# A change to a kernel

A Trainium2 kernel in raw Bass. Each change is traced through the code before it is run; then its result is given, and at the end why.

## The inputs

From the reference program:

~~~python
kernel_name = 'mk_xattn_ffn_d2_seqx_r8_913b9a'
~~~

The reference program's inputs, by name, type and shape:

~~~text
x: float32 [2, 256, 128]
ctx_1024: float32 [2, 512, 128]
mask_SxS2_ik0: int32 [256, 512]
L0_xattn_w_q: float32 [128, 128]
L0_xattn_b_q: float32 [128]
L0_xattn_w_k: float32 [128, 128]
L0_xattn_b_k: float32 [128]
L0_xattn_w_v: float32 [128, 128]
L0_xattn_b_v: float32 [128]
L0_xattn_w_out: float32 [128, 128]
L0_xattn_b_out: float32 [128]
L0_ffn_gate_w: float32 [16, 128]
L0_ffn_gate_bias: float32 [16]
L0_ffn_w1: float32 [16, 96, 128]
L0_ffn_w2: float32 [16, 128, 96]
L0_ffn_w3: float32 [16, 96, 128]
L0_ffn_ws1: float32 [96, 128]
L0_ffn_ws2: float32 [128, 96]
L0_ffn_ws3: float32 [96, 128]
L1_xattn_Wq: float32 [128, 128]
L1_xattn_bq: float32 [128]
L1_xattn_Wk: float32 [128, 128]
L1_xattn_bk: float32 [128]
L1_xattn_Wv: float32 [128, 128]
L1_xattn_bv: float32 [128]
L1_xattn_Wo: float32 [128, 128]
L1_xattn_bo: float32 [128]
L1_xattn_ln_g: float32 [128]
L1_xattn_ln_b: float32 [128]
L1_ffn_gate_w: float32 [128, 8]
L1_ffn_w1: float32 [8, 128, 256]
L1_ffn_b1: float32 [8, 256]
L1_ffn_ln1_g: float32 [8, 256]
L1_ffn_ln1_b: float32 [8, 256]
L1_ffn_w2: float32 [8, 256, 128]
L1_ffn_b2: float32 [8, 128]
L1_ffn_ln_g: float32 [128]
L1_ffn_ln_b: float32 [128]
~~~

## The kernel

This version passes the check below. Parts that the changes do not touch are left out, as marked.

~~~python
from contextlib import ExitStack
import numpy as np
import concourse.bass as bass
from concourse import mybir
F32, BF16, I32 = mybir.dt.float32, mybir.dt.bfloat16, mybir.dt.int32
ALU = mybir.AluOpType
ACT = mybir.ActivationFunctionType
AX = mybir.AxisListType
B, S, S2, D = 2, 256, 512, 128
H, DK = 16, 8
QT, KT = S // 128, S2 // 128
PARTS = 3
STACK = PARTS * PARTS * DK
PAD_ROW, MAX_ROW = 64, 96
MG = 2
ROWS_K = MAX_ROW + MG * PARTS
E0, I0 = 16, 96
T0 = E0 * I0 // 128
# ... lines 19 to 22 left out
VW = 32
# ... lines 24 to 32 left out
HEADS = B * H
# ... lines 34 to 37 left out
def attention_ffn_kernel(nc, x, ctxT, mask, maskT, attn_w, cols, rows, gate_bias, ties, ident,
                         gate0, gate1, wg0, wu0, wd0, wsd0, select0, wu1, bu1, wd1, bd1, out):
    ctx = ExitStack()
    with ctx:
        def sb(name, shape, dt=F32):
            return ctx.enter_context(nc.sbuf_tensor(name, shape, dt))
        def sem(name):
            return ctx.enter_context(nc.semaphore(name))
# ... lines 46 to 54 left out
        experts_w = sb("experts_w", [128, 2 * (T0 * 128 + I0) + T0 * D])
        early = sb("early", [128, 4 * (2 * S2 + PARTS * S2 // 2)])
        shared_area = sb("shared_area", [128, T0 * 128])
        aw = sb("aw", [128, 2, 4, 128])
        W_K, W_Q, W_V, W_O = 0, 1, 2, 3
# ... lines 60 to 70 left out
        wd0_sb = experts_w[:, 2 * up_cols:2 * up_cols + T0 * D].rearrange("p (t d) -> p t d", t=T0)
        wsd0_sb = sb("wsd0_sb", [I0, D])
        sel_f = shared_area[0:PARTS * E0, :].rearrange("p (t r) -> p t r", t=T0)
# ... lines 74 to 78 left out
        sel = sb("sel", [PARTS * E0, T0, 128], BF16)
# ... lines 80 to 94 left out
        k_stack = sb("k_stack", [ROWS_K, B, H, S2], BF16)
        q_stack = sb("q_stack", [ROWS_K, B, H, S], BF16)
        v_ext = [sb(f"v_ext{l}", [128, B * KT, H * (DK + 1) + VW - DK - 1]) for l in range(2)]
        v_heads = [v[:, :, 0:H * (DK + 1)].rearrange("p t (h c) -> p t h c", h=H) for v in v_ext]
        row_max = sb("row_max", [128, 2, QT, MG])
        max_rest = sb("max_rest", [128, QT, MG])
        max_part = sb("max_part", [128, 2, QT, 128], BF16)
        pick = sb("pick", [ROWS_K, MG])
        signs = sb("signs", [ROWS_K, MG, 2], BF16)
# ... lines 104 to 111 left out
        res = [[x_sb[:, b] for b in range(B)]] + [
            [sb(f"res{s}{b}", [128, QT, D])[:] for b in range(B)] for s in range(1, 3)]
        res.append(res[1])
        res_bias = {s: [sb(f"res_bias{s}{b}", [128, QT, D]) for b in range(B)] for s in (0, 3)}
        res_bias[2] = res_bias[0]
        norm = {n: [sb(f"norm_{n}{b}", [128, QT, D]) for b in range(B)] for n in ("a0", "f0", "f1")}
        norm["a1n"], norm["a1"], norm["out"] = norm["a0"], norm["f0"], norm["f0"]
# ... lines 119 to 122 left out
        xT = {n: [sb(f"xT_{n}{b}", [128, S]) for b in range(B)] for n in ("a0", "f0")}
        xT["a1n"], xT["f1"] = xT["a0"], xT["f0"]
# ... lines 125 to 137 left out
        c_part = sb("c_part", [128, QT, PARTS, E0], BF16)
        c_rest = sb("c_rest", [128, QT, E0])
        c_rows = [sb(f"c_rows{b}", [PARTS * E0, S], BF16) for b in range(B)]
        cT1 = [sb(f"cT1{b}", [E1, S]) for b in range(B)]
# ... lines 142 to 148 stand in the diff
        st1 = sb("st1", [128, 4, 6])
        mv1 = sb("mv1", [128, 2, 4, 2])
        ve1 = sb("ve1", [128, 4])
        minus_mean = sb("minus_mean", [128, 4])
# ... lines 153 to 156 left out
        bank = ctx.enter_context(nc.psum_tensor("bank", [128, 8, 512], F32))
        MISC, OUT = 7, 6
        ld = {n: sem(f"ld_{n}") for n in ("ctx0", "ctx1", "x", "aw0", "aw1", "col", "row", "ident", "mask_q", "mask_k",
                                          "router", "wg0", "wu0", "wd0", "sel", "wu1", "bu1", "wd1")}
# ... lines 161 to 187 left out
        v_copied = [sem(f"v_copied{i}") for i in range(2 * B)]
        v_ready = [sem(f"v_ready{i}") for i in range(2 * B)]
        misc_ready = sem("misc_ready")
        misc_free = sem("misc_free")
# ... lines 192 to 197 stand in the diff
        pv_done = sem("pv_done")
        o_copied = sem("o_copied")
        att_done = sem("att_done")
        attT_done = sem("attT_done")
# ... lines 202 to 213 left out
        c_spread = sem("c_spread")
        tie_ready = sem("tie_ready")
        hid0_ready = sem("hid0_ready")
# ... lines 217 to 227 left out
        dve_step = sem("dve_step")
        pool_step = sem("pool_step")
        block = ctx.enter_context(nc.Block())
        use = {}
# ... lines 232 to 241 stand in the diff
            def misc(name):
                if use:
                    pe.wait_ge(misc_free, len(use))
                use[name] = len(use) + 1
            def k_projection(i):
                l, b = divmod(i, B)
                pe.wait_ge(ld[f"ctx{b}"], 16)
                pe.wait_ge(ld[f"aw{l}"], 16)
                mm(bank[:, i, :], aw[:, l, W_K, :], ctxT_sb[:, b, :], start=True, stop=True).then_inc(k_proj, 1)
            def v_projection(i, at):
                l, b = divmod(i, B)
                pe.wait_ge(ld[f"ctx{b}"], 16)
                pe.wait_ge(ld[f"aw{l}"], 16)
                if at == 3:
                    pe.wait_ge(k_evacuated, 4)
                for t in range(KT):
                    last = mm(bank[:, at, t * D:(t + 1) * D], ctxT_sb[:, b, t * 128:(t + 1) * 128],
                              aw[:, l, W_V, :], start=True, stop=True)
                last.then_inc(v_proj, 1)
            def transpose_tokens(n, b):
# ... lines 262 to 264 left out
                misc(f"xT_{n}{b}")
                for t in range(QT):
                    last = pe.transpose(bank[:, MISC, t * 128:(t + 1) * 128], norm[n][b][:, t, :], idf[:, :])
                last.then_inc(misc_ready, 1)
            def q_projection(l, b):
                n = ("a0", "a1n")[l]
                pe.wait_ge(xT_ready[n], b + 1)
                misc(f"q{l}{b}")
                mm(bank[:, MISC, 0:S], aw[:, l, W_Q, :], xT[n][b][:, :], start=True, stop=True).then_inc(misc_ready, 1)
            def score_rows(n, qt):
                l, b, h = n // HEADS, n % HEADS // H, n % H
                if n == 0 and qt == 0:
                    pe.wait_ge(first_stacked, 16 * (PARTS + 1))
                    pe.wait_ge(k_evacuated, 2)
                if n == HG and qt == 0:
                    pe.wait_ge(second_stacked, 16 * (PARTS + 1))
                if n == 2 * HG and qt == 0:
                    pe.wait_ge(k_stacked[0], 16 * PARTS)
                    pe.wait_ge(q_stacked[0], 16)
# ... lines 284 to 289 stand in the diff
                   k_stack[0:STACK, b, h, :], start=True, stop=True).then_inc(for_max, 1)
            def keep_busy(at, count):
                for _ in range(count):
                    mm(bank[:, at, :], idb[:, :], k_part[0][:, 0, :], start=True, stop=True)
            def max_transpose(g):
# ... lines 295 to 305 stand in the diff
                    if n % MG == 0:
                        pe.wait_ge(max_copied, n // MG + 1)
                    if n == 0:
# ... lines 309 to 317 left out
                    if n == HEADS:
                        pe.wait_ge(hid0_ready, B * PAIRS0)
                    if n >= 2:
                        pe.wait_ge(exp_done, n - 1)
                at = 2 + 2 * (n % 2)
                if l == 0:
                    mm(bank[:, at + kts[0] // 2, :], idb[:, :],
                       bias_k[:, kts[0]:kts[0] + 2, :].rearrange("p t q -> p (t q)"), start=True, stop=False)
                for kt in kts:
                    o = bank[:, at + kt // 2, kt % 2 * S:(kt % 2 + 1) * S]
                    last = mm(o, k_stack[:, b, h, kt * 128:(kt + 1) * 128], q_stack[:, b, h, :],
                              start=(l == 1), stop=(l == 1 or kt == kts[-1]))
                if kts[-1] == KT - 1:
                    last.then_inc(scores_ready, 1)
            def values(g, pair):
# ... lines 333 to 343 left out
                for kt in range(2 * pair, 2 * pair + 2):
                    for j in range(HG):
                        h = g % NG * HG + j
                        last = mm(bank[VW * j:VW * (j + 1), OUT, 0:S], v_ext[l][:, b * KT + kt, h * (DK + 1):h * (DK + 1) + VW],
                                  probs[:, (g * HG + j) % (2 * HG), kt * S:(kt + 1) * S],
                                  start=(kt == 0), stop=(kt == KT - 1))
                if pair == 1:
                    last.then_inc(pv_done, 1)
            def o_transpose(g):
                pe.wait_ge(o_copied, g + 1)
                misc(f"o{g}")
                for t in range(QT):
                    last = pe.transpose(bank[:, MISC, t * 128:(t + 1) * 128], o_sb[:, g % 2, t * 128:(t + 1) * 128], idf[:, :])
                last.then_inc(misc_ready, 1)
            def att_transpose(l, b):
                pe.wait_ge(att_done, NG * (l * B + b + 1))
                misc(f"attT{l}{b}")
                for t in range(QT):
                    last = pe.transpose(bank[:, MISC, t * 128:(t + 1) * 128], att[l][b][:, t, :], idf[:, :])
                last.then_inc(misc_ready, 1)
            def out_projection(l, b):
                pe.wait_ge(attT_done, l * B + b + 1)
                misc(f"out{l}{b}")
                for t in range(QT):
                    last = mm(bank[:, MISC, t * D:(t + 1) * D], attT[l][b][:, t * 128:(t + 1) * 128], aw[:, l, W_O, :],
                              start=True, stop=True)
                last.then_inc(misc_ready, 1)
            def gate_logits(l, b):
                n, e, w = (("f0", E0, g0_sb), ("f1", E1, g1_sb))[l]
                pe.wait_ge(xT_ready[n], b + 1)
                pe.wait_ge(ld["router"], 16 * 4)
                misc(f"gate{l}{b}")
                for t in range(QT):
                    last = mm(bank[:, MISC, t * e:(t + 1) * e], xT[n][b][:, t * 128:(t + 1) * 128], w[:, :],
                              start=True, stop=True)
                last.then_inc(misc_ready, 1)
            def combine_transpose(l, b):
                pe.wait_ge(combined[l], b + 1)
                misc(f"c{l}{b}")
                for t in range(QT):
                    if l == 0:
                        o = bank[0:PARTS * E0, MISC, 0:128].bitcast(BF16)
                        last = pe.transpose(o[:, t * 128:(t + 1) * 128], c_part[:, t].rearrange("p a e -> p (a e)"), idb[:, :])
                    else:
                        last = pe.transpose(bank[0:E1, MISC, t * 128:(t + 1) * 128], combine[1][b][:, t, :], idf[:, :])
                last.then_inc(misc_ready, 1)
            def bias_down1(b):
                pe.wait_ge(c_ready[1], b + 1)
                misc(f"b2{b}")
                for t in range(QT):
                    last = mm(bank[:, MISC, t * D:(t + 1) * D], cT1[b][:, t * 128:(t + 1) * 128], bd1_sb[:, :],
# ... lines 395 to 421 stand in the diff
                    mm(bank[0:m, at + j, 0:S], wg0_sb[:, t * 128:t * 128 + m], xT["f0"][b][:, :], start=True, stop=True)
# ... lines 423 to 442 stand in the diff
                if w == 1:
                    pe.wait_ge(exp_done, 2 * HEADS)
                if w == 0:
# ... lines 446 to 449 left out
                for t in range(QT):
# ... lines 451 to 453 left out
                    mm(o, xT["f1"][b][:, t * 128:(t + 1) * 128],
                       wu1_sb[:, 2 * i:2 * i + 2, :].rearrange("p e n -> p (e n)"), start=True, stop=False)
                    last = mm(o, ones_parts[:, 0:128], bu1_rows[:, 2 * i * H1:(2 * i + 2) * H1], start=False, stop=True)
                last.then_inc(up1_ready, 1)
            def transpose1(b, i):
                w = b * (E1 // 2) + i
                for e in range(2):
# ... lines 461 to 464 left out
                    for half in range(2):
                        for t in range(QT):
                            at = half * S + t * 128
                            last = pe.transpose(bank[:, 4 + e, at:at + 128],
                                                hn1[:, w % 2, t, e, half * 128:(half + 1) * 128], idf[:, :])
                        last.then_inc(tr1_ready, 1)
            def down1(b, i):
# ... lines 472 to 477 left out
                for e in range(2):
                    pe.wait_ge(gelu_done, 4 * w + 2 * (e + 1))
                    for t in range(QT):
                        for half in range(2):
                            last = mm(bank[:, OUT, (e * QT + t) * D:(e * QT + t + 1) * D],
                                      hid1[:, w % 2, 2 * e + half, t * 128:(t + 1) * 128],
                                      wd1_sb[:, 2 * (2 * i + e) + half, :], start=(half == 0), stop=(half == 1))
                last.then_inc(down1_done, 1)
            def attention(l, extra):
                for s in range(HEADS + PV_LAG):
                    n, columns = l * HEADS + s, s in head_of_step[l]
                    m = l * HEADS + head_of_step[l].get(s, 0)
                    transposes = s % MG == 1 and 0 <= (s - 3) // MG < HEADS // MG
                    at_once = columns and m == n - MG - 1
# ... lines 492 to 495 left out
                    if transposes and at_once:
                        max_transpose(l * HEADS // MG + (s - 3) // MG)
# ... lines 498 to 503 left out
                    if transposes and not at_once:
                        max_transpose(l * HEADS // MG + (s - 3) // MG)
# ... lines 506 to 511 left out
                    for at, f in extra:
                        if at == s:
# ... lines 514 to 528 left out
            keep_busy(5, 14)
            attention(0, [
                (27, lambda: att_transpose(0, 0)),
# ... lines 532 to 593 stand in the diff
            score_rows(HEADS + 3, 1)
            keep_busy(2, 2)
            attention(1, [
# ... lines 597 to 603 left out
                (36, lambda: combine_transpose(1, 0)),
# ... lines 605 to 622 left out
            combine_transpose(1, 1)
# ... lines 624 to 637 left out
        def _(dve):
# ... lines 639 to 646 left out
            tt, ts, copy = dve.tensor_tensor, dve.tensor_scalar, dve.tensor_copy
# ... lines 648 to 652 left out
            def normalise(n, b, src):
                dve.wait_ge(rstd_ready[n], b + 1)
                for t in range(QT):
                    ins = ts(norm[n][b][:, t, :], src[:, t, :], mean_var[n, b][:, t, 0:1], rstd[n, b][:, t:t + 1],
                             ALU.subtract, ALU.mult)
                    if n in normed:
                        ins.then_inc(normed[n], 1)
                    else:
                        (then if t == QT - 1 else noted)(ins)
            def xT_copy(n, b):
                dve.wait_ge(misc_ready, use[f"xT_{n}{b}"])
                if n == "a1n":
                    then(ts(xT[n][b][:, :], bank[:, MISC, 0:S], col[:, COL_LNG:COL_LNG + 1],
                            col[:, COL_LNB:COL_LNB + 1], ALU.mult, ALU.add))
                else:
                    then(copy(xT[n][b][:, :], bank[:, MISC, 0:S]))
                dve.sem_inc(xT_ready[n], 1)
                dve.sem_inc(misc_free, 1)
            def q_split(l, b):
# ... lines 672 to 675 left out
                dve.wait_ge(misc_ready, use[f"q{l}{b}"])
                then(ts(q_part[b][:, 0, :], bank[:, MISC, 0:S], col[:, c:c + 1], None, ALU.add))
                then(dve.scalar_tensor_tensor(out=q_rest[:, :], in0=bank[:, MISC, 0:S], scalar=col[:, c:c + 1],
                                              in1=q_part[b][:, 0, :], op0=ALU.add, op1=ALU.subtract))
                dve.sem_inc(misc_free, 1)
                then(copy(q_part[b][:, 1, :], q_rest[:, :]))
                tt(q_part[b][:, 2, :], q_rest[:, :], q_part[b][:, 1, :], ALU.subtract).then_inc(q_parts[i], 1)
            def head_max(n, qt):
                dve.wait_ge(for_max, 2 * n + qt + 1)
                g = n // MG
                if g >= 2 and n % MG == 0 and qt == 0:
                    dve.wait_ge(max_parts, g - 1)
                o = row_max[:, g % 2, qt, n % MG:n % MG + 1]
                if 2 * n + qt >= 2:
                    dve.wait_ge(max_done, 2 * n + qt - 1)
                if n == 0:
                    dve.wait_ge(mask_ready, 1)
                if n < HEADS:
                    ins = dve.tensor_tensor_reduce(discard[:, qt, :], bank[:, qt, :], bias_q[:, qt, :], 1.0, LOWEST,
# ... lines 695 to 698 left out
            def divide(g):
                l, b = g // (B * NG), g % (B * NG) // NG
                dve.wait_ge(misc_ready, use[f"o{g}"])
# ... lines 702 to 705 left out
                dve.sem_inc(att_done, 1)
                dve.sem_inc(misc_free, 1)
            def attT_copy(l, b):
                dve.wait_ge(misc_ready, use[f"attT{l}{b}"])
                then(copy(attT[l][b][:, :], bank[:, MISC, 0:S]))
                dve.sem_inc(attT_done, 1)
                dve.sem_inc(misc_free, 1)
            def add_attention(l, b):
                s = 2 * l
                dve.wait_ge(misc_ready, use[f"out{l}{b}"])
                dve.wait_ge(res_bias_ready[s], b + 1)
                r = res[s + 1][b]
                then(tt(r, bank[:, MISC, 0:S].rearrange("p (t d) -> p t d", t=QT), res_bias[s][b][:, :, :], ALU.add))
                dve.sem_inc(misc_free, 1)
                if s + 1 == 3:
                    dve.sem_inc(res_ready[3], 1)
                norm_stats(("f0", "f1")[l], b, r)
            def ranks(values, e, beats_ge, beats_gt):
                mine = values.unsqueeze(3).to_broadcast([128, QT, e, e])
                other = values.unsqueeze(2).to_broadcast([128, QT, e, e])
                ge, gt = beats_ge[:, :, 0:e, 0:e], beats_gt[:, :, 0:e, 0:e]
                noted(tt(ge, other, mine, ALU.is_ge))
                then(tt(gt, other, mine, ALU.is_gt))
                for t in range(QT):
                    ins = tt(ge[:, t], ge[:, t], tie[:, 0:e, 0:e], ALU.mult)
                    (then if t == QT - 1 else noted)(ins)
                for t in range(QT):
                    ins = tt(gt[:, t], gt[:, t], ge[:, t], ALU.max)
                    (then if t == QT - 1 else noted)(ins)
                then(dve.tensor_reduce(r_rank[:, :, 0:e], gt, AX.X, ALU.add))
            def route0(b, part):
                v = r_biased[:, :, :].rearrange("p t (g k) -> p t g k", g=GROUPS0)
                c = combine[0][b]
                if part == 0:
# ... lines 740 to 744 left out
                    for t in range(QT):
                        ins = tt(r_biased[:, t, :], r_score[:, t, :], gbias[:, :], ALU.add)
                        (then if t == QT - 1 else noted)(ins)
                    for i, (op, lo) in enumerate(((ALU.max, 0), (ALU.min, 0), (ALU.max, 2), (ALU.min, 2))):
                        ins = tt(r_pair[:, i], v[:, :, :, lo], v[:, :, :, lo + 1], op)
                        (then if i == 3 else noted)(ins)
                    noted(tt(r_top[:, 0], r_pair[:, 0], r_pair[:, 2], ALU.max))
                    noted(tt(r_top[:, 1], r_pair[:, 0], r_pair[:, 2], ALU.min))
                    then(tt(r_top[:, 2], r_pair[:, 1], r_pair[:, 3], ALU.max))
                    then(tt(r_top[:, 1], r_top[:, 1], r_top[:, 2], ALU.max))
                    then(tt(r_gsum[:, :, :], r_top[:, 0], r_top[:, 1], ALU.add))
                elif part == 1:
                    ranks(r_gsum[:, :, :], GROUPS0, r_ge, r_gt)
                    noted(ts(r_keep[:, :, :], r_rank[:, :, 0:GROUPS0], 2.0, None, ALU.is_lt))
                    then(ts(r_drop[:, :, :], r_rank[:, :, 0:GROUPS0], 2.0, LOWEST, ALU.is_ge, ALU.mult))
                    for t in range(QT):
                        keep = r_keep[:, t, :].unsqueeze(2).to_broadcast([128, GROUPS0, E0 // GROUPS0])
                        ins = tt(v[:, t], v[:, t], keep, ALU.mult)
                        (then if t == QT - 1 else noted)(ins)
                    for t in range(QT):
                        drop = r_drop[:, t, :].unsqueeze(2).to_broadcast([128, GROUPS0, E0 // GROUPS0])
                        ins = tt(v[:, t], v[:, t], drop, ALU.add)
# ... lines 767 to 769 left out
                else:
                    then(dve.scalar_tensor_tensor(out=c[:, :, :], in0=r_rank[:, :, :], scalar=4.0, in1=r_score[:, :, :],
                                                  op0=ALU.is_lt, op1=ALU.mult))
# ... lines 773 to 775 left out
                    for t in range(QT):
                        ins = ts(c[:, t, :], c[:, t, :], r_small[:, 1, t:t + 1], 2.5, ALU.mult, ALU.mult)
                        (then if t == QT - 1 else noted)(ins)
                    then(copy(c_part[:, :, 0, :], c[:, :, :]))
                    then(tt(c_rest[:, :, :], c[:, :, :], c_part[:, :, 0, :], ALU.subtract))
                    then(copy(c_part[:, :, 1, :], c_rest[:, :, :]))
                    tt(c_part[:, :, 2, :], c_rest[:, :, :], c_part[:, :, 1, :], ALU.subtract).then_inc(combined[0], 1)
            def c_copy(l, b):
                dve.wait_ge(misc_ready, use[f"c{l}{b}"])
                if l == 0:
                    then(copy(c_rows[b][:, :], bank[0:PARTS * E0, MISC, 0:128].bitcast(BF16)))
                else:
                    then(copy(cT1[b][:, :], bank[0:E1, MISC, 0:S]))
                dve.sem_inc(c_ready[l], 1)
                dve.sem_inc(misc_free, 1)
            def gate_shift1(b):
                dve.wait_ge(misc_ready, use[f"gate1{b}"])
                src = bank[:, MISC, 0:QT * E1].rearrange("p (t e) -> p t e", t=QT)
                then(dve.tensor_reduce(r_small[:, 0, :], src, AX.X, ALU.max))
                then(tt(r_score[:, :, 0:E1], src, r_small[:, 0, :].unsqueeze(2).to_broadcast([128, QT, E1]), ALU.subtract))
                dve.sem_inc(misc_free, 1)
                dve.sem_inc(gate_in, 1)
            def route1(b, part):
                e = r_exp[:, :, 0:E1]
                if part == 0:
# ... lines 801 to 803 left out
                    then(tt(r_score[:, :, 0:E1], e, r_small[:, 1, :].unsqueeze(2).to_broadcast([128, QT, E1]), ALU.mult))
# ... lines 805 to 807 left out
                then(dve.scalar_tensor_tensor(out=c[:, :, :], in0=r_rank[:, :, 0:E1], scalar=2.0, in1=r_score[:, :, 0:E1],
                                              op0=ALU.is_lt, op1=ALU.mult))
                then(dve.tensor_reduce(r_small[:, 0, :], c[:, :, :], AX.X, ALU.add))
                then(dve.reciprocal(r_small[:, 1, :], r_small[:, 0, :]))
# ... lines 812 to 829 stand in the diff
                    ins = tt(res[2][b][:, t, :], bank[:, OUT, t * D:(t + 1) * D], res[1][b][:, t, :], ALU.add)
                    ins.then_inc(res_ready[2], 1)
                dve.wait_ge(res_ready[2], QT * (b + 1))
                norm_stats("a1", b, res[2][b])
# ... lines 834 to 846 left out
            def normalise1(b, i):
# ... lines 848 to 851 left out
                for e in range(2):
                    ts(hn1[:, w % 2, 0, e, :], bank[:, 2 * (w % 2), e * H1:(e + 1) * H1],
                       mv1[:, w % 2, e, 0:1], rs1[:, w % 2, e:e + 1], ALU.subtract, ALU.mult).then_inc(norm1_done[0], 1)
            def start_acc(b):
                dve.wait_ge(misc_ready, use[f"b2{b}"])
                then(tt(acc[b][:, :, :], bank[:, MISC, 0:S].rearrange("p (t d) -> p t d", t=QT), norm["f1"][b][:, :, :], ALU.add))
                dve.sem_inc(misc_free, 1)
            def accumulate1(b, i):
                w = b * (E1 // 2) + i
                dve.wait_ge(down1_done, w + 1)
                for e in range(2):
# ... lines 863 to 866 left out
                    for t in range(QT):
                        at = (e * QT + t) * D
                        dve.scalar_tensor_tensor(out=acc[b][:, t, :], in0=bank[:, OUT, at:at + D],
                                                 scalar=combine[1][b][:, t, 2 * i + e:2 * i + e + 1], in1=acc[b][:, t, :],
                                                 op0=ALU.mult, op1=ALU.add).then_inc(acc_done, 1)
# ... lines 872 to 874 left out
            def finish(b):
                g = row[:, ROW_NAMES.index("lnf_g"), :]
                o = norm["out"][b]
                dve.wait_ge(var_ready["out"], QT * (b + 1))
                for t in range(QT):
                    ins = dve.scalar_tensor_tensor(out=o[:, t, :], in0=acc[b][:, t, :], scalar=mean_var["out", b][:, t, 0:1],
                                                   in1=g, op0=ALU.subtract, op1=ALU.mult)
# ... lines 882 to 884 left out
                for t in range(QT):
                    dve.scalar_tensor_tensor(out=result[:, b, t, :], in0=o[:, t, :], scalar=rstd["out", b][:, t:t + 1],
                                             in1=res_bias[3][b][:, t, :], op0=ALU.mult, op1=ALU.add).then_inc(stored_ready, 1)
            def attention(l, extra):
                for s in range(HEADS + PV_LAG):
# ... lines 890 to 894 left out
                    for at, f in extra:
                        if at == s - 0.5:
# ... lines 897 to 899 left out
                    for at, f in extra:
                        if at == s:
# ... lines 902 to 907 left out
            def first_k_third():
                dve.wait_ge(k_second, 1)
                tt(k_part[0][:, 2, :], k_rest[0][:, :], k_part[0][:, 1, :], ALU.subtract).then_inc(k_parts[0], 1)
            dve.memset(k_stack[PAD_ROW:MAX_ROW, 0].bitcast(F32), 0.0).then_inc(k_zeroed[0], 1)
# ... lines 912 to 916 left out
            own = idf[MAX_ROW:ROWS_K, MAX_ROW:ROWS_K].rearrange("p (j a) -> p j a", j=MG)
            dve.tensor_reduce(pick[MAX_ROW:ROWS_K, :], own, AX.X, ALU.add).then_inc(picked, 1)
            normalise("a0", 0, x_sb[:, 0])
            dve.wait_ge(picked, 1)
            ts(signs[MAX_ROW:ROWS_K, :, :], pick[MAX_ROW:ROWS_K, :].unsqueeze(2).to_broadcast([ROWS_K - MAX_ROW, MG, 2]),
               -1.0, None, ALU.mult).then_inc(signs_ready, 1)
# ... lines 923 to 925 left out
            normalise("a0", 1, x_sb[:, 1])
# ... lines 927 to 929 left out
            ts(bias_q[:, :, :], mask_q[:, :, :], 0.0, MASKED, ALU.is_equal, ALU.mult).then_inc(mask_ready, 1)
            q_split(0, 1)
            def column_bias():
                dve.wait_ge(ld["mask_k"], 16)
                ts(bias_k[:, :, :], mask_k[:, :, :], 0.0, MASKED, ALU.is_equal, ALU.mult).then_inc(mask_ready, 1)
            attention(0, [
                (2, lambda: column_bias()),
                (27.5, lambda: attT_copy(0, 0)),
                (29, lambda: add_attention(0, 0)),
                (29.5, lambda: normalise("f0", 0, res[1][0])),
                (30.5, lambda: xT_copy("f0", 0)),
# ... lines 941 to 964 stand in the diff
            hidden0(1, 0)
            normalise("a1", 0, res[2][0])
            norm_stats("a1n", 0, norm["a1"][0])
            hidden0(1, 1)
            normalise("a1n", 0, norm["a1"][0])
            xT_copy("a1n", 0)
            q_split(1, 0)
            hidden0(1, 2)
            hidden0(1, 3)
            hidden0(1, 4)
            hidden0(1, 5)
            head_max(HEADS + 0, 0)
# ... lines 977 to 983 stand in the diff
            head_max(HEADS + 3, 1)
            attention(1, [
                (4.5, lambda: add_experts0(1)),
                (6, lambda: normalise("a1", 1, res[2][1])),
                (6, lambda: norm_stats("a1n", 1, norm["a1"][1])),
                (7.5, lambda: normalise("a1n", 1, norm["a1"][1])),
# ... lines 990 to 993 left out
                (30.5, lambda: normalise("f1", 0, res[3][0])),
# ... lines 995 to 998 left out
                (37, lambda: c_copy(1, 0)),
# ... lines 1000 to 1008 left out
            normalise("f1", 1, res[3][1])
# ... lines 1010 to 1023 left out
            c_copy(1, 1)
# ... lines 1025 to 1040 left out
        def _(act):
# ... lines 1042 to 1047 left out
            def k_second_part(i):
                act.wait_ge(k_rest_ready[i], 1)
                act.copy(k_part[i][:, 1, :], k_rest[i][:, :]).then_inc(k_second, 1)
# ... lines 1051 to 1053 left out
            def load_table(k, function):
                act.wait_ge(half_ready, 2)
                act.activation(table[:, k:k + 1], minus_half[:, 0:1], function)
            load_table(0, ACT.Exp)
            act.copy(k_stack[PAD_ROW:MAX_ROW, 1].bitcast(F32),
                     zero[PAD_ROW:MAX_ROW, :].unsqueeze(2).to_broadcast([MAX_ROW - PAD_ROW, H, S2 // 2])).then_inc(k_zeroed[1], 1)
            act.wait_ge(ld["col"], 16)
            def v_copy(i, at):
                l, b = divmod(i, B)
                act.wait_ge(v_proj, i + 1)
                act.wait_ge(v_zeroed[l], 2)
                act.copy(v_heads[l][:, b * KT:(b + 1) * KT, :, 0:DK],
                         bank[:, at, :].rearrange("p (t h d) -> p t h d", t=KT, h=H)).then_inc(v_copied[i], 1)
# ... lines 1067 to 1076 left out
            def k_sign(b, half):
                n = H // 2
                act.wait_ge(signs_ready, 1)
                pair = signs[MAX_ROW:ROWS_K, :, :].rearrange("p j c -> p (j c)").bitcast(F32)
                act.copy(k_stack[MAX_ROW:ROWS_K, b, half * n:(half + 1) * n].rearrange("p (g j) s -> p g (j s)", j=MG).bitcast(F32)
                         .rearrange("p g (j s) -> p g j s", j=MG),
                         pair.unsqueeze(1).unsqueeze(3).to_broadcast([ROWS_K - MAX_ROW, n // MG, MG, S2 // 2]))\
                    .then_inc(k_signed[b], 1)
            k_sign(0, 0)
            k_sign(0, 1)
            def sel_cast():
                act.wait_ge(ld["sel"], 16)
# ... lines 1089 to 1100 stand in the diff
                    act.wait_ge(mask_ready, 2)
                act.wait_ge(scores_ready, n + 1)
                if n >= 2 * HG:
                    act.wait_ge(pv_done, g - 1)
                at = 2 + 2 * (n % 2)
                act.activation(probs[:, n % (2 * HG), :], bank[:, at:at + 2, :].rearrange("p a n -> p (a n)"), ACT.Exp,
                               scale=SCALE).then_inc(exp_done, 1)
            def o_copy(g):
                act.wait_ge(pv_done, g + 1)
                if g >= 2:
                    act.wait_ge(misc_ready, use[f"o{g - 2}"])
                act.copy(o_sb[:, g % 2, :], bank[:, OUT, 0:S]).then_inc(o_copied, 1)
            def gate_exponential(l, b):
                e, src = (E0, bank[:, MISC, 0:QT * E0].rearrange("p (t e) -> p t e", t=QT)) if l == 0 else \
                    (E1, r_score[:, :, 0:E1])
                if l == 0:
                    act.wait_ge(misc_ready, use[f"gate0{b}"])
# ... lines 1118 to 1125 left out
                if l == 0:
                    act.wait_ge(gate_exp[l], b + 1)
                    act.sem_inc(misc_free, 1)
            def attention(l, extra):
                for s in range(HEADS + PV_LAG):
                    if s % MG == 1 and 0 <= (s - 3) // MG < HEADS // MG:
                        max_copy(l * HEADS // MG + (s - 3) // MG)
                    if s in head_of_step[l]:
                        exponentials(l * HEADS + head_of_step[l][s])
                    if s % HG == (PV_LAG - 1) % HG and s >= PV_LAG:
                        o_copy(l * B * NG + (s - PV_LAG) // HG)
# ... lines 1137 to 1157 stand in the diff
                ins.then_inc(silu_done, 1)
            def normalise1(b, i):
                w = b * (E1 // 2) + i
                act.wait_ge(rstd1_ready, w + 1)
# ... lines 1162 to 1179 left out
            attention(0, [
                (5, lambda: k_sign(1, 0)),
                (8, lambda: k_sign(1, 1)),
                (24, lambda: sel_cast()),
                (31, lambda: gate_exponential(0, 0)),
                (37, lambda: load_table(1, ACT.Silu)),
# ... lines 1186 to 1219 stand in the diff
                (32, lambda: gate_exponential(1, 0)),
                (39, lambda: normalise1(0, 0)),
            ])
            gelu1(0, 0)
# ... lines 1224 to 1227 left out
            load_table(5, ACT.Gelu)
# ... lines 1229 to 1240 left out
        def _(pool):
# ... lines 1242 to 1250 left out
            def add_row(s, b, name):
                r = row[:, ROW_NAMES.index(name), :].unsqueeze(1).to_broadcast([128, QT, D])
# ... lines 1253 to 1259 left out
                pool.tensor_tensor(res_bias[s][b][:, :, :], res[s][b], r, ALU.add).then_inc(res_bias_ready[s], 1)
# ... lines 1261 to 1264 left out
            def q_zero(b):
                pool.memset(q_stack[PAD_ROW:MAX_ROW, b].bitcast(F32), 0.0).then_inc(q_zeroed[b], 1)
# ... lines 1267 to 1279 left out
            def v_bias(i):
                l, b = divmod(i, B)
                pool.wait_ge(v_copied[i], 1)
                pool.wait_ge(ld["row"], 16)
                v = v_heads[l][:, b * KT:(b + 1) * KT, :, 0:DK]
                bias = row[:, ROW_NAMES.index(f"bv{l}"), :].rearrange("p (h d) -> p h d", h=H)
                pool.tensor_tensor(v, v, bias.unsqueeze(1).to_broadcast([128, KT, H, DK]), ALU.add)\
                    .then_inc(v_ready[i], 1)
# ... lines 1288 to 1294 stand in the diff
                then(pool.tensor_copy(part[0], m))
                then(pool.tensor_tensor(max_rest[:, :, :], m, part[0], ALU.subtract))
                then(pool.tensor_copy(part[1], max_rest[:, :, :]))
                pool.tensor_tensor(part[2], max_rest[:, :, :], part[1], ALU.subtract).then_inc(max_parts, 1)
# ... lines 1299 to 1318 left out
            def maxima(groups, extra):
                for g in groups:
                    max_split(g)
                    for at, f in extra:
                        if at == g:
# ... lines 1324 to 1330 left out
            maxima(range(0, HEADS // MG), [
# ... lines 1332 to 1345 left out
                (13, lambda: root("f0", 0)),
            ])
            root("f0", 1)
# ... lines 1349 to 1351 left out
            maxima(range(HEADS // MG, 2 * HEADS // MG), [
# ... lines 1353 to 1357 left out
            def root1(w):
                pool.wait_ge(var1_ready, 4 * (w + 1))
                then(pool.tensor_scalar(ve1[:, :], mv1[:, w % 2, :, 1], EPS, None, ALU.add))
                then(pool.tensor_scalar(minus_mean[:, :], mv1[:, w % 2, :, 0], -1.0, None, ALU.mult))
# ... lines 1362 to 1365 left out
                pool.tensor_tensor(shift1[:, w % 2, :], minus_mean[:, :], rs1[:, w % 2, :], ALU.mult).then_inc(rstd1_ready, 1)
# ... lines 1367 to 1380 left out
        def _(sp):
# ... lines 1382 to 1419 left out
            sp.dma_start(sel_f[:, :, :], select0).then_inc(ld["sel"], 16)
# ... lines 1421 to 1443 left out
            sp.wait_ge(down0_done, 2 * PAIRS0)
# ... lines 1445 to 1452 left out
def kernel(**inputs):
# ... lines 1454 to 1468 left out
    index = np.arange(E0)
# ... lines 1470 to 1502 left out
~~~

## The check

Each version is built for the chip and then run in the instruction-level simulator with its race detector on. The run must end, and the outputs must be finite and agree with the reference within bounds. A version can fail by a data race, a semaphore race, a deadlock, NaN or inf, wrong values, a read of memory that it has not written, or a refusal by the build. The simulator fills memory that was never written with NaN and refuses most reads of bytes that still belong to an earlier tile.

## Change 1, to the kernel above

~~~diff
--- before.py
+++ after.py
@@ -142,7 +142,6 @@
         def late(at, size, pattern, **kw):
             return early[:, at:at + size].rearrange(pattern, **kw)
         silu_g, gated, hid0 = [late(i * 4 * S, 4 * S, "p (u j s) -> p u j s", u=2, j=2) for i in range(3)]
-        c_sb = late(12 * S, 4 * S, "p (u j s) -> p u j s", u=2, j=2)
         hn1 = late(12 * S, 2 * QT * 2 * H1, "p (u t e n) -> p u t e n", u=2, t=QT, e=2)
         hid1 = late(12 * S + 2 * QT * 2 * H1, 8 * S, "p (u k s) -> p u k s", u=2, k=4)
         PAIRS0 = T0 // 2 + 1
@@ -192,6 +191,7 @@
         for_max = sem("for_max")
         max_done = sem("max_done")
         max_parts = sem("max_parts")
+        max_turned = sem("max_turned")
         max_copied = sem("max_copied")
         scores_ready = sem("scores_ready")
         exp_done = sem("exp_done")
@@ -232,10 +232,15 @@
         def column_step(l, m):
             return m + (FIRST_LAGS[m] if l == 0 and m < len(FIRST_LAGS) else LAG)
         head_of_step = [{column_step(l, m): m for m in range(HEADS)} for l in range(2)]
-        def banks0(b, i):
-            if b == 0:
-                return (0, 4, 2)[i % 3], i - 3
-            return (4, 2)[i % 2], PAIRS0 + i - 2 if i >= 2 else 4 + i
+        SHARED = T0 // 2
+        UNITS = [[SHARED, *range(SHARED)], [*range(SHARED), SHARED]]
+        def unit(b, i):
+            return b * PAIRS0 + UNITS[b].index(i)
+        def up_bank(u):
+            return (2, 4)[u % 2] if u else 0
+        def spread_bank(b, i):
+            n = b * SHARED + i
+            return MISC if n == B * SHARED - 1 else (1, 0)[n % 2]
         @block.tensor
         def _(pe):
             mm = pe.matmul
@@ -284,6 +289,8 @@
                 if n >= H and h == 0 and qt == 0:
                     pe.wait_ge(k_stacked[l * B + b], 16 * PARTS)
                     pe.wait_ge(q_stacked[l * B + b], 16)
+                if n == HEADS and qt == 0:
+                    pe.wait_ge(hid0_ready, unit(1, SHARED - 2) + 1)
                 if n >= 1:
                     pe.wait_ge(max_done, 2 * (n - 1) + qt + 1)
                 mm(bank[:, qt, :], q_stack[0:STACK, b, h, qt * 128:(qt + 1) * 128],
@@ -295,11 +302,12 @@
                 pe.wait_ge(max_parts, g + 1)
                 if g == 0:
                     pe.wait_ge(consts_ready, 1)
-                misc(f"max{g}")
-                o = bank[:, MISC, 0:S // 2].bitcast(BF16)
+                else:
+                    pe.wait_ge(max_copied, g)
+                o = bank[:, MISC, S:S + S // 2].bitcast(BF16)
                 for t in range(QT):
                     last = pe.transpose(o[:, t * 128:(t + 1) * 128], max_part[:, g % 2, t, :], idb[:, :])
-                last.then_inc(misc_ready, 1)
+                last.then_inc(max_turned, 1)
             def score_cols(n, kts):
                 l, b, h = n // HEADS, n % HEADS // H, n % H
                 if kts[0] == 0:
@@ -395,27 +403,36 @@
                               start=True, stop=True)
                 last.then_inc(misc_ready, 1)
             def spread0(b, i):
+                n = b * SHARED + i
                 if i == 0:
                     pe.wait_ge(sel_ready, 1)
                     pe.wait_ge(c_ready[0], b + 1)
-                misc(f"spread{b * PAIRS0 + i}")
+                if n == 1:
+                    pe.wait_ge(hid0_ready, unit(0, SHARED) + 1)
+                if n >= 2:
+                    pe.wait_ge(hid0_ready, unit(*divmod(n - 2, SHARED)) + 1)
+                at = spread_bank(b, i)
+                if at == MISC:
+                    pe.wait_ge(misc_free, len(use))
+                    pe.wait_ge(max_copied, HEADS // MG)
+                    use["spread"] = len(use) + 1
                 for j in range(2):
-                    last = mm(bank[:, MISC, j * S:(j + 1) * S], sel[:, 2 * i + j, :], c_rows[b][:, :], start=True, stop=True)
-                last.then_inc(misc_ready, 1)
+                    last = mm(bank[:, at, j * S:(j + 1) * S], sel[:, 2 * i + j, :], c_rows[b][:, :], start=True, stop=True)
+                last.then_inc(c_spread, 1)
             def up0(b, i):
-                u = b * PAIRS0 + i
-                at, before = banks0(b, i)
+                u = unit(b, i)
+                at = up_bank(u)
                 if u == 0:
                     pe.wait_ge(max_done, 2 * HEADS)
                     pe.wait_ge(ld["wg0"], 16)
                     pe.wait_ge(ld["wu0"], 16)
                 if u == 1:
                     pe.wait_ge(exp_done, HEADS)
-                if i == 0:
+                if UNITS[b][0] == i:
                     pe.wait_ge(xT_ready["f0"], b + 1)
-                if before >= 0:
-                    pe.wait_ge(hid0_ready, before + 1)
-                shared = i == PAIRS0 - 1
+                if u >= 3:
+                    pe.wait_ge(hid0_ready, u - 1)
+                shared = i == SHARED
                 m = I0 if shared else 128
                 for j in range(1 if shared else 2):
                     t = 2 * i + j
@@ -423,20 +440,22 @@
                     last = mm(bank[0:m, at + j, S:2 * S], wu0_sb[:, t * 128:t * 128 + m], xT["f0"][b][:, :], start=True, stop=True)
                 last.then_inc(gu_ready, 1)
             def down0(b, i):
-                u = b * PAIRS0 + i
-                shared = i == PAIRS0 - 1
+                u = unit(b, i)
+                shared = i == SHARED
+                first, end = UNITS[b][0] == i, UNITS[b][-1] == i
                 pe.wait_ge(hid0_ready, u + 1)
                 if u == 0:
                     pe.wait_ge(o_copied, B * NG)
                     pe.wait_ge(ld["wd0"], 32)
-                if b == 1 and i == 0:
+                if b == 1 and first:
                     pe.wait_ge(res_ready[2], QT)
                 m = I0 if shared else 128
-                for j in range(1 if shared else 2):
+                tiles = 1 if shared else 2
+                for j in range(tiles):
                     w = wsd0_sb[:, :] if shared else wd0_sb[:, 2 * i + j, :]
                     for t in range(QT):
                         last = mm(bank[:, OUT, t * D:(t + 1) * D], hid0[0:m, u % 2, j, t * 128:(t + 1) * 128], w,
-                                  start=(i == 0 and j == 0 and t == 0), stop=shared, skip_group_check=True)
+                                  start=(first and j == 0 and t == 0), stop=(end and j == tiles - 1), skip_group_check=True)
                 last.then_inc(down0_done, 1)
             def up1(b, i):
                 w = b * (E1 // 2) + i
@@ -532,62 +551,62 @@
                 (28, lambda: out_projection(0, 0)),
                 (30, lambda: transpose_tokens("f0", 0)),
                 (31, lambda: gate_logits(0, 0)),
-                (36, lambda: up0(0, 0)),
+                (36, lambda: up0(0, SHARED)),
             ])
+            up0(0, 0)
+            combine_transpose(0, 0)
             up0(0, 1)
             o_transpose(B * NG - 1)
-            up0(0, 2)
-            combine_transpose(0, 0)
             spread0(0, 0)
             spread0(0, 1)
+            down0(0, SHARED)
             att_transpose(0, 1)
-            spread0(0, 2)
             down0(0, 0)
             out_projection(0, 1)
+            up0(0, 2)
+            spread0(0, 2)
             down0(0, 1)
-            spread0(0, 3)
             up0(0, 3)
             transpose_tokens("f0", 1)
+            spread0(0, 3)
+            down0(0, 2)
             gate_logits(0, 1)
             up0(0, 4)
             spread0(0, 4)
-            down0(0, 2)
+            down0(0, 3)
+            up0(0, 5)
             spread0(0, 5)
-            up0(0, 5)
-            down0(0, 3)
             down0(0, 4)
-            up0(0, 6)
+            up0(1, 0)
             down0(0, 5)
-            up0(1, 0)
+            up0(1, 1)
             combine_transpose(0, 1)
-            down0(0, 6)
             spread0(1, 0)
-            up0(1, 1)
             spread0(1, 1)
             down0(1, 0)
-            spread0(1, 2)
             up0(1, 2)
             transpose_tokens("a1n", 0)
             q_projection(1, 0)
+            spread0(1, 2)
             down0(1, 1)
+            up0(1, 3)
             spread0(1, 3)
-            up0(1, 3)
+            down0(1, 2)
+            up0(1, 4)
             spread0(1, 4)
-            up0(1, 4)
-            down0(1, 2)
             down0(1, 3)
+            up0(1, 5)
             spread0(1, 5)
-            up0(1, 5)
             score_rows(HEADS + 0, 0)
             score_rows(HEADS + 0, 1)
             down0(1, 4)
             score_rows(HEADS + 1, 0)
-            up0(1, 6)
+            up0(1, SHARED)
             score_rows(HEADS + 1, 1)
             down0(1, 5)
             score_rows(HEADS + 2, 0)
             score_rows(HEADS + 2, 1)
-            down0(1, 6)
+            down0(1, SHARED)
             keep_busy(2, 1)
             score_rows(HEADS + 3, 0)
             keep_busy(2, 1)
@@ -812,18 +831,23 @@
                 tt(c[:, :, :], c[:, :, :], r_small[:, 1, :].unsqueeze(2).to_broadcast([128, QT, E1]), ALU.mult)\
                     .then_inc(combined[1], 1)
             def hidden0(b, i):
-                u = b * PAIRS0 + i
-                at, _ = banks0(b, i)
+                u = unit(b, i)
+                at = up_bank(u)
                 dve.wait_ge(silu_done, u + 1)
                 if u >= 2:
                     dve.wait_ge(down0_done, u - 1)
-                if i == T0 // 2:
+                if i == SHARED:
                     tt(hid0[0:I0, u % 2, 0, :], silu_g[0:I0, u % 2, 0, :], bank[0:I0, at, S:2 * S], ALU.mult)\
                         .then_inc(hid0_ready, 1)
                     return
                 then(tt(gated[:, u % 2], silu_g[:, u % 2], bank[:, at:at + 2, S:2 * S], ALU.mult))
-                dve.wait_ge(c_spread, b * (T0 // 2) + i + 1)
-                tt(hid0[:, u % 2], gated[:, u % 2], c_sb[:, u % 2], ALU.mult).then_inc(hid0_ready, 1)
+                dve.wait_ge(c_spread, b * SHARED + i + 1)
+                c = spread_bank(b, i)
+                tt(hid0[:, u % 2], gated[:, u % 2], bank[:, c, :].rearrange("p (j s) -> p j s", j=2), ALU.mult)\
+                    .then_inc(hid0_ready, 1)
+                if c == MISC:
+                    dve.wait_ge(hid0_ready, u + 1)
+                    dve.sem_inc(misc_free, 1)
             def add_experts0(b):
                 dve.wait_ge(down0_done, (b + 1) * PAIRS0)
                 for t in range(QT):
@@ -941,24 +965,24 @@
                 (31, lambda: route0(0, 0)),
                 (33.5, lambda: route0(0, 1)),
                 (34, lambda: route0(0, 2)),
-                (39, lambda: route0(0, 3)),
+                (38, lambda: route0(0, 3)),
             ])
+            hidden0(0, SHARED)
+            c_copy(0, 0)
             divide(B * NG - 1)
-            c_copy(0, 0)
             hidden0(0, 0)
             attT_copy(0, 1)
             hidden0(0, 1)
             add_attention(0, 1)
-            normalise("f0", 1, res[1][1])
             hidden0(0, 2)
+            normalise("f0", 1, res[1][0 + 1])
             xT_copy("f0", 1)
             hidden0(0, 3)
             route0(1, 0)
+            hidden0(0, 4)
             route0(1, 1)
-            hidden0(0, 4)
+            hidden0(0, 5)
             route0(1, 2)
-            hidden0(0, 5)
-            hidden0(0, 6)
             route0(1, 3)
             c_copy(0, 1)
             add_experts0(0)
@@ -977,7 +1001,7 @@
             head_max(HEADS + 0, 1)
             head_max(HEADS + 1, 0)
             head_max(HEADS + 1, 1)
-            hidden0(1, 6)
+            hidden0(1, SHARED)
             head_max(HEADS + 2, 0)
             head_max(HEADS + 2, 1)
             head_max(HEADS + 3, 0)
@@ -1089,12 +1113,10 @@
                 act.copy(sel[:, :, :], sel_f[:, :, :]).then_inc(sel_ready, 1)
             def max_copy(g):
                 b, h = g % (HEADS // MG) // (H // MG), g % (H // MG) * MG
-                act.wait_ge(misc_ready, use[f"max{g}"])
+                act.wait_ge(max_turned, g + 1)
                 act.copy(q_stack[MAX_ROW:ROWS_K, b, h:h + MG, :],
-                         bank[MAX_ROW:ROWS_K, MISC, 0:S // 2].bitcast(BF16).unsqueeze(1)
+                         bank[MAX_ROW:ROWS_K, MISC, S:S + S // 2].bitcast(BF16).unsqueeze(1)
                          .to_broadcast([ROWS_K - MAX_ROW, MG, S])).then_inc(max_copied, 1)
-                act.wait_ge(max_copied, g + 1)
-                act.sem_inc(misc_free, 1)
             def exponentials(n):
                 g = n // HG
                 if n == 0:
@@ -1137,21 +1159,13 @@
                     for at, f in extra:
                         if at == s:
                             f()
-            def c_evacuate(b, i):
-                u = b * PAIRS0 + i
-                if u >= 2:
-                    act.wait_ge(hid0_ready, u - 1)
-                act.wait_ge(misc_ready, use[f"spread{u}"])
-                act.copy(c_sb[:, u % 2], bank[:, MISC, :].rearrange("p (j s) -> p j s", j=2)).then_inc(c_spread, 1)
-                act.wait_ge(c_spread, b * (PAIRS0 - 1) + i + 1)
-                act.sem_inc(misc_free, 1)
             def silu(b, i):
-                u = b * PAIRS0 + i
-                at, _ = banks0(b, i)
+                u = unit(b, i)
+                at = up_bank(u)
                 if u >= 2:
                     act.wait_ge(hid0_ready, u - 1)
                 act.wait_ge(gu_ready, u + 1)
-                if i == T0 // 2:
+                if i == SHARED:
                     ins = act.activation(silu_g[0:I0, u % 2, 0, :], bank[0:I0, at, 0:S], ACT.Silu)
                 else:
                     ins = act.activation(silu_g[:, u % 2], bank[:, at:at + 2, 0:S], ACT.Silu)
@@ -1186,34 +1200,17 @@
             ])
             for i in range(4):
                 act.wait_ge(k_written[i], 16)
+            silu(0, SHARED)
             silu(0, 0)
-            c_evacuate(0, 0)
-            c_evacuate(0, 1)
             silu(0, 1)
-            c_evacuate(0, 2)
-            c_evacuate(0, 3)
             silu(0, 2)
             silu(0, 3)
             gate_exponential(0, 1)
+            load_table(2, ACT.Silu)
             silu(0, 4)
-            c_evacuate(0, 4)
             silu(0, 5)
-            load_table(2, ACT.Silu)
-            c_evacuate(0, 5)
-            silu(0, 6)
-            silu(1, 0)
-            c_evacuate(1, 0)
-            silu(1, 1)
-            c_evacuate(1, 1)
-            c_evacuate(1, 2)
-            silu(1, 2)
-            c_evacuate(1, 3)
-            silu(1, 3)
-            silu(1, 4)
-            c_evacuate(1, 4)
-            c_evacuate(1, 5)
-            silu(1, 5)
-            silu(1, 6)
+            for i in UNITS[1]:
+                silu(1, i)
             load_table(3, ACT.Exp)
             attention(1, [
                 (36, lambda: load_table(4, ACT.Gelu)),
@@ -1288,7 +1285,7 @@
             def max_split(g):
                 pool.wait_ge(max_done, 2 * MG * (g + 1))
                 if g >= 2:
-                    pool.wait_ge(misc_ready, use[f"max{g - 2}"])
+                    pool.wait_ge(max_turned, g - 1)
                 m = row_max[:, g % 2, :, :]
                 own = max_part[:, g % 2, :, MAX_ROW:ROWS_K].rearrange("p t (j a) -> p t j a", j=MG)
                 part = [own[:, :, :, a] for a in range(PARTS)]
~~~

### Trace

1. The diff in order:
   - `c_sb` (bytes in `early`) is removed.
   - Semaphore `max_turned` is added.
   - `banks0` is replaced by `unit`, `up_bank` and `spread_bank`.
   - `score_rows(HEADS, 0)` gains a wait on `hid0_ready`.
   - `max_transpose` leaves `misc` and writes MISC columns 256:384.
   - `spread0` writes bank 1, 0 or MISC and increments `c_spread`.
   - `up0` and `down0` are renumbered by unit.
   - The PE order between the attentions changes.
   - `hidden0` reads the spread from PSUM and may increment `misc_free`.
   - The DVE order changes.
   - `max_copy` waits on `max_turned`.
   - `c_evacuate` is removed and the ACT order changes.
   - `max_split` waits on `max_turned`.

2. Constants: T0 = 12, SHARED = 6, PAIRS0 = 7. `UNITS[0]` is [6,0,1,2,3,4,5] and `UNITS[1]` is [0..6]. So unit(0,6) = 0, unit(0,i) = i+1, unit(1,i) = 7+i. `up_bank` gives bank 0 for u = 0, banks 4 and 5 for odd u, and 2 and 3 for even u from 2. The PE, DVE and ACT lists all follow the order 0..13 of units.

3. Is an up bank overwritten early? u = 0 waits `max_done` 64, which frees bank 0 of layer 0's row scores. u = 1 waits `exp_done` 32, which frees banks 2 to 5. From u = 3 the wait is `hid0_ready >= u - 1`, so unit u-2 in the same banks is consumed; its hidden product follows its silu through `silu_done`. For u = 13 the wait is 12, covering unit 11 in bank 4. These close.

4. Is a spread bank overwritten early? n = 0 goes to bank 1, behind u = 0's `max_done` 64 on the PE queue. n = 1 goes to bank 0 and waits `hid0_ready` 1, the shared unit. n = 2 waits unit(0,0)+1 = 2; n = 8 waits unit(1,0)+1 = 8; n = 10 waits unit(1,2)+1 = 10. The next users of banks 0 and 1 are the layer 1 row scores, which wait unit(1,4)+1 = 12, past n = 10 (bank 1) and n = 9 (bank 0). Both banks are free by then.

5. SBUF ring buffers: `silu_g` slot u%2 is guarded by `hid0_ready >= u-1`, and `hid0` slot u%2 by `down0_done >= u-1`. `gated` is DVE-only, between ordered steps. `hidden0` now has one PSUM input in each `tensor_tensor`: `bank` with `silu_g`, then `bank` with `gated`. The Trainium skill's PSUM page allows VectorE at most one PSUM tensor input, so both are legal.

6. Accumulation in OUT: `start` is set on the first tile at t = 0 only, for unit 0 (the shared one) when b = 0 and for i = 0 when b = 1. The shared hidden tile uses K = 96 rows but the output covers all 128 partitions, so the clear covers the bank's four quadrants. Batch 1 waits `res_ready[2]` 2. Nothing is lost.

7. Does the new order between the attentions block? PE `combine_transpose(0, 0)` needs route0 part 3, issued at DVE step 38. `o_transpose(7)` needs the free from `c_copy(0, 0)`, before `divide` on DVE. `hidden0(0, 1)` needs `down0_done` 1, from `down0(0, SHARED)`. `transpose_tokens("f0", 1)` needs the normalise after `hidden0(0, 2)`, whose needs include `down0_done` 2 and `c_spread` 3, both issued earlier on PE. `hidden0(0, 3)` needs 3 downs: shared, 0, 1. `silu(0, 4)` follows the gate exponential, whose logits come before `up0(0, 4)`. `down0(1, 0)` needs `add_experts0(0)`, which needs 7 downs, all issued. This stretch moves.

8. The max path: turn g+1 waits `max_copied` g, `max_copy(g)` waits `max_turned` g+1, and `max_split(g)` waits `max_turned` g-1, so `max_part` slot g%2 has been read. The counts agree. The bytes, columns 256:384, are disjoint from most MISC uses, which stay in 0:256; only the last spread takes all 512, and it waits `max_copied` 16.

9. Can the max transpose meet another engine in bank 7? `max_transpose` no longer waits `misc_free`, so PE may write columns 256:384 while DVE reads 0:256 in `divide`. The Trainium skill's PSUM page says such a pair collides by bank and quadrant even at disjoint columns. Lines of the attention loop are left out, but no printed wait orders them. Possible, depending on timing and on whether the race detector counts by bank or by bytes.

10. The last spread, spread0(1, 5): n = 11, at = MISC. It waits `misc_free >= len(use)`; call that K-1. Then `use["spread"] = len(use) + 1` = K. Its matmuls end with `last.then_inc(c_spread, 1)`. Who increments `misc_ready` for entry K? The old code had `last.then_inc(misc_ready, 1)`; the new `spread0` has no such line. `hidden0(1, 5)` adds only `dve.sem_inc(misc_free, 1)`, making it K. So `misc_ready` stays K-1 while `use` holds K names.

11. Do other changed places balance this? The removed max uses dropped their name, `misc_ready` increment and `misc_free` increment together. The removed `c_evacuate` uses likewise. Every remaining `misc(...)` caller raises `misc_ready` by one. The imbalance of one comes from this spread alone.

12. Following it onward: the next misc use in attention(1), an `o_transpose` or a layer 1 transpose, passes `misc_free >= K`, takes number K+1, and raises `misc_ready` to K. Its reader, such as `divide`, executes `dve.wait_ge(misc_ready, use[...])` with K+1. The next PE misc use would raise it to K+1, but first waits `misc_free >= K+1`, which only that reader supplies. PE and DVE wait on each other for ever; ACT and Pool then stall behind them.

13. Weighing: the hang in layer 1 is certain on every schedule, since it is pure counting. The bank 7 overlap of step 9 comes earlier in the run but is only possible, at disjoint bytes. The forecast is a deadlock in the second attention, with a bank conflict report as the lesser alternative.

Verdict before the run: it deadlocks (chance of passing: 3 in 100).

### Result

The version failed with a data race.

~~~text
PsumBankConflict: PSUM bank conflict (core 0): PE WRITE(bank) and the earlier Activation READ(bank) both use PSUM bank 7, partitions 96-127, and nothing orders them: the earlier instruction is Activation instruction #37 and engine PE is only synchronized with Activation instructions through #36.
Prior Instruction I-3187 : ACT TensorCopy wait:S[max_turned]>=6 out=[dt.bfloat16@q_stack_set+788992:[[8192, 6], [1, 512]]] in=[dt.bfloat16@bank_set+794112:[[8192, 6], [0, 2], [1, 256]]]  update:S[max_copied]++1
Current Instruction I-329 :  PE Matmult wait:S[misc_free]>=4 out=[dt.float32@bank_set+3584:[[4096, 128], [1, 128]]] in=[dt.float32@idf_set:[[128, 128], [1, 128]], dt.float32@o_sb_set:[[512, 128], [1, 128]]] start_tensor_calc=True stop_tensor_calc=True is_transpose=True tile_size=(128, 128) tile_position=(0, 0) 
~~~

## Trying a fix

Step 9 found the unordered bank 7; the message shows its reverse pair. PE's I-329, an `o_transpose`, waits only `misc_free` 4 while ACT's I-3187, `max_copy(5)` behind `max_turned` 6, reads partitions 96-127. Both directions need waits. Steps 10 to 12's spread count is mended too.

~~~diff
--- before.py
+++ after.py
@@ -245,7 +245,10 @@
         def _(pe):
             mm = pe.matmul
+            turned = []
             def misc(name):
                 if use:
                     pe.wait_ge(misc_free, len(use))
+                if turned:
+                    pe.wait_ge(max_copied, len(turned))
                 use[name] = len(use) + 1
             def k_projection(i):
@@ -305,4 +308,7 @@
                 else:
                     pe.wait_ge(max_copied, g)
+                if use:
+                    pe.wait_ge(misc_free, len(use))
+                turned.append(g)
                 o = bank[:, MISC, S:S + S // 2].bitcast(BF16)
                 for t in range(QT):
@@ -416,5 +422,4 @@
                     pe.wait_ge(misc_free, len(use))
                     pe.wait_ge(max_copied, HEADS // MG)
-                    use["spread"] = len(use) + 1
                 for j in range(2):
                     last = mm(bank[:, at, j * S:(j + 1) * S], sel[:, 2 * i + j, :], c_rows[b][:, :], start=True, stop=True)
@@ -846,7 +851,4 @@
                 tt(hid0[:, u % 2], gated[:, u % 2], bank[:, c, :].rearrange("p (j s) -> p j s", j=2), ALU.mult)\
                     .then_inc(hid0_ready, 1)
-                if c == MISC:
-                    dve.wait_ge(hid0_ready, u + 1)
-                    dve.sem_inc(misc_free, 1)
             def add_experts0(b):
                 dve.wait_ge(down0_done, (b + 1) * PAIRS0)
~~~

Each `misc` use now follows every issued turn's copy, and each turn follows every freed use, so the engines alternate in bank 7. The last spread takes no number; `down0(1, 5)` waits `hid0_ready` 13 on PE before any later bank 7 write, so its read is covered. The blocking order in the attentions matches the passing kernel's. The remaining risk is a hidden fault in the reordered stretch or in left-out lines. Chance of passing: 82 in 100.

The patched version passed the check.

The run confirms that the patched kernel passes the check, with both edits together; the spread edit was not tested alone, and the version was not run on a chip. It is a cure that keeps `max_turned` and columns 256:384, and gives up the overlap of max turns with other bank 7 uses. "waits only `misc_free` 4" is false of `o_transpose`, which has `pe.wait_ge(o_copied, g + 1)` too; neither wait covers that copy.

## Why change 1 failed

The deciding rule is in the Trainium skill's PSUM page: two engines may not access one bank in the same 32-partition quadrant at once, even at disjoint columns. Before the change, `act.wait_ge(max_copied, g + 1)` and `act.sem_inc(misc_free, 1)` made the next bank 7 use wait for the copy.

A chip would be harmed whenever the two overlap in time: that page gives a `PSUM_COLLISION` error and wrong data in the reads.

The trace in hindsight. Step 8 passed the layout because "columns 256:384, are disjoint from most MISC uses", a test by bytes. Step 9 then applied the bank rule, but only to `max_transpose` writing while DVE reads. It did not take the reverse, another PE write during ACT's `max_copy`.

Step 9 made the report depend on timing, and step 13 ranked the overlap as "only possible" and forecast the deadlock first. Whether the two accesses meet on a chip depends on timing, but the missing order is fixed by the code, and the pair falls in the first attention, before the last spread is issued.

The second fault, in steps 10 to 12, holds by the printed counts: `use["spread"]` takes a number that no `misc_ready` increment matches. The hang itself was not run, as the conflict came first. The patched version does not have it, since the last spread takes no number and `hidden0` no longer raises `misc_free` for it.

To carry over. When one user of a shared PSUM bank leaves the bank's common free/ready count for its own columns and semaphore, check every remaining access to that bank against each departed access of another engine, by bank and quadrant and in both directions. An unordered pair early in the run outranks a hang that comes later.
